# A change to a kernel

A Trainium2 kernel in raw Bass. Each change is traced through the code before it is run; then its result is given, and at the end why.

## The inputs

From the reference program:

~~~python
kernel_name = 'mk_recurrent_d2_jaxref_r8_f7e1cc'
~~~

The reference program's inputs, by name, type and shape:

~~~text
L0_attn_x: float32 [4, 256, 256]
L0_attn_Wq: float32 [256, 256]
L0_attn_Wk: float32 [256, 256]
L0_attn_Wv: float32 [256, 256]
L0_attn_Wo: float32 [256, 256]
L0_ffn_router_weight: float32 [16, 256]
L0_ffn_router_bias: float32 [16]
L0_ffn_gate_up_proj: float32 [16, 256, 512]
L0_ffn_gate_up_proj_bias: float32 [16, 512]
L0_ffn_down_proj: float32 [16, 256, 256]
L0_ffn_down_proj_bias: float32 [16, 256]
L1_attn_Wqk: float32 [256, 256]
L1_attn_bqk: float32 [256]
L1_attn_Wv: float32 [256, 256]
L1_attn_bv: float32 [256]
L1_attn_Wu: float32 [256, 256]
L1_attn_bu: float32 [256]
L1_attn_Wo: float32 [256, 256]
L1_attn_bo: float32 [256]
L1_attn_ln_g: float32 [256]
L1_attn_ln_b: float32 [256]
L1_ffn_router_w: float32 [256, 32]
L1_ffn_w_gate: float32 [32, 256, 96]
L1_ffn_w_up: float32 [32, 256, 96]
L1_ffn_w_down: float32 [32, 96, 256]
L1_ffn_ws_gate: float32 [256, 512]
L1_ffn_ws_up: float32 [256, 512]
L1_ffn_ws_down: float32 [512, 256]
~~~

## The kernel

This version passes the check below. Parts that the changes do not touch are left out, as marked.

~~~python
import concourse.bass as bass
from concourse import mybir
from contextlib import ExitStack
P = 128
D = 256
KD = D // P
TOK = 1024
NTT = TOK // P
# ... lines 9 to 16 stand in the diff
LIMIT, ALPHA = 7.0, 1.702
EPS = 1e-5
def tiles_needed(experts):
    n = TOK * TOPK // P + experts - 1
# ... lines 21 to 27 stand in the diff
    p, f = np.arange(P)[:, None], np.arange(P)[None, :]
    c[:, C_ID:C_ID + P] = p == f
    c[:, C_IOTA:C_IOTA + P] = f
    c[:, C_TOK:C_TOK + NTT] = p + P * np.arange(NTT)[None, :]
    c[:, C_MASK:C_MASK + P] = np.where(f > p, MASKED, 0.0)
    c[:, C_TRI:C_TRI + P] = p < f
    c[:, C_BD:C_BD + P] = p // DH == f // DH
    half = DH // 2
    freq = (np.float32(1.0) / np.float32(10000.0) ** (np.arange(half, dtype=np.float32) / np.float32(half))).astype(np.float32)
# ... lines 37 to 49 stand in the diff
        def sb(name, shape, dt=f32):
            return ctx.enter_context(nc.sbuf_tensor(name, shape, dt))
        def sem(name):
            return ctx.enter_context(nc.semaphore(name))
        xn_dram = [nc.dram_tensor(f"xn_rows{n}", (TOK, D), f32, kind="Internal").ap() for n in (0, 1)]
        ys_dram = [nc.dram_tensor(f"sorted_rows{n}", (nt * P, D), f32, kind="Internal").ap()
                   for n, nt in ((0, NT0), (1, NT1))]
        cst = sb("cst", [P, C_END])
        ident = cst[:, C_ID:C_ID + P]
# ... lines 59 to 62 left out
        ident_bf = sb("ident_bf", [P, P], bf16)
        mask_bf = sb("mask_bf", [P, P], bf16)
        tri_bf = sb("tri_bf", [P, P], bf16)
        ones_bf = sb("ones_bf", [P, P], bf16)
        ones_e = sb("ones_e", [P, E1])
# ... lines 68 to 81 left out
        wo0_sb = sb("wo0", [P, KD, D])
        b768_sb = sb("b768", [P, 3 * D])
        lnb_sb = sb("lnb", [P, D])
        wr0_sb = sb("wr0", [P, KD, E0])
        wr1_sb = sb("wr1", [P, KD, E1])
        rb0_sb = sb("rb0", [P, E0])
        gub_bf = sb("gub_bf", [96, 2 * F0], bf16)
# ... lines 89 to 110 stand in the diff
        ubuf = til[:, 2048:2560].rearrange("p (s n) -> p s n", s=2)
        sig = til[:, 2560:3072].rearrange("p (s n) -> p s n", s=2)
# ... lines 113 to 121 stand in the diff
        fbuf = til[:, 3584:4096].rearrange("p (s n) -> p s n", s=2)
        fsig = til[:, 4096:4608].rearrange("p (s n) -> p s n", s=2)
        rou = sb("rou", [P, 3584])
        oh = rou[:, 0:512].bitcast(bf16)
        sl4 = rou[:, 512:1536]
# ... lines 127 to 135 stand in the diff
        s1r = big[:, 4096:6144].rearrange("p (t n) -> p t n", t=NTT)
        rowtmp = big[:, 6144:10240].rearrange("p (w t n) -> p w t n", w=2, t=NTT)
        bnst = sb("bnst", [P, NTT, 6])
# ... lines 139 to 155 left out
        slotu = [sb(f"slotu{n}", [P, NTT * TOPK], u32) for n in (0, 1)]
# ... lines 157 to 159 left out
        gidx = sb("gidx", [P, NT1], u32)
        wtile = sb("wtile", [P, NT1])
        texf = sb("texf", [P, NT1])
        texi = sb("texi", [P, NT1], i32)
# ... lines 164 to 171 stand in the diff
            "cst_in", "x_in", "wr_in", "bias_in", "wqkv_in", "experts0_in", "experts1_in", "wqvu1_in",
            "small1_in", "tables1_in"))
        s_cbf = sem("casts_done")
# ... lines 175 to 179 left out
        class Layer:
            def __init__(self, n):
# ... lines 182 to 214 left out
                self.y_ready = sem(f"weighted_ready{n}")
                self.y_stored = [sem(f"weighted_stored{n}_{j}") for j in range(4)]
                self.icol4 = sem(f"index_rows{n}")
                self.cg_full = [sem(f"four_rows{n}_{j}") for j in range(2)]
                self.cg_read = sem(f"four_rows_read{n}")
                self.f_ready = sem(f"expert_sum_ready{n}")
# ... lines 221 to 233 stand in the diff
            "ln1_var", "ln1_sd", "a1_ready", "a1T_done", "a1T_ready", "wo1_done", "s1_ready",
            "shared_up_done", "shared_sig", "shared_ready", "shared_down_done"))
# ... lines 236 to 253 stand in the diff
            sp.dma_start(xr[:, :, :], x.rearrange("(t p) d -> p t d", p=P)).then_inc(s_x, 16)
            sp.dma_start(cst[:, :], consts).then_inc(s_cst, 16)
            sp.dma_start(wr0_sb[:, :, :], wr0).then_inc(s_wr, 16)
            sp.dma_start(rb0_sb[:, :], rb0.partition_broadcast(P)).then_inc(s_wr, 16)
            sp.dma_start(wqkv_sb[:, :, :], wqkv0).then_inc(s_wqkv, 16)
            sp.dma_start(wo0_sb[:, :, :], wo0).then_inc(s_wqkv, 16)
            for j in range(3):
                sp.dma_start(gub_f[32 * j:32 * j + E0, :], gub0).then_inc(s_bias, 16)
                sp.dma_start(dnb_f[32 * j:32 * j + E0, :], dnb0).then_inc(s_bias, 16)
            sp.dma_start(wr1_sb[:, :, :], wr1).then_inc(s_small1, 16)
            sp.dma_start(b768_sb[:, :], b768.partition_broadcast(P)).then_inc(s_small1, 16)
            sp.dma_start(lnb_sb[:, :], lnrow[1:2, :].partition_broadcast(P)).then_inc(s_small1, 16)
            def store_xn(s):
                for i in range(NTT):
                    sp.wait_ge(s.xn_ready, i + 1)
                    sp.dma_start(xn_dram[s.n][i * P:(i + 1) * P, :], xn[:, i, :]).then_inc(s.xn_stored, 16)
            def store_tiles(s):
                rows = ys_dram[s.n].rearrange("(t p) d -> t p d", p=P)
                with sp.Fori(0, s.NT // 4) as g:
                    for j in range(4):
                        t = g * 4 + j
                        sp.wait_ge(s.y_ready, t + 1)
                        sp.dma_start(rows[t], ybuf[:, j, :]).then_inc(s.y_stored[j], 16)
            store_xn(L[0])
            sp.wait_ge(L[0].qkv_done, NTT)
# ... lines 279 to 286 stand in the diff
            sp.dma_start(wsdn_sb, wsdn).then_inc(s_tab1, 16)
            sp.dma_start(wo1_sb, wo1).then_inc(s_tab1, 16)
            sp.dma_start(lng_sb, lnrow[0:1, :].partition_broadcast(P)).then_inc(s_tab1, 16)
            sp.dma_start(bo1_sb, bo1.partition_broadcast(P)).then_inc(s_tab1, 16)
            store_xn(L[1])
            store_tiles(L[1])
            for i in range(NTT):
                sp.wait_ge(L[1].g_done, i + 1)
                sp.dma_start(out[i * P:(i + 1) * P, :], xr[:, i, :]).then_inc(s_out, 16)
            sp.wait_ge(s_out, 16 * NTT)
        @block.gpsimd
        def _(po):
            chain = [0]
            def link(ins):
                chain[0] += 1
                ins.then_inc(s_pool, 1)
                po.wait_ge(s_pool, chain[0])
            held = po.alloc_register("held")
            po.reg_mov(held, 0)
            def here():
                po.reg_add(held, held, 0)
            def gather_tiles(s):
                ge(po, s.xn_stored, 16 * NTT)
                po.wait_ge(s.idx_ready, 1)
                def one(t, j):
                    if not isinstance(t, int) or t >= 4:
                        po.wait_ge(s.xgT_done, t - 3)
                    po.tensor_copy(idxs[:, j:j + 1], gidx[:, bass.ds(t, 1)]).then_inc(s.icol, 1)
                    po.wait_ge(s.icol, t + 1)
                    here()
# ... lines 317 to 327 stand in the diff
                po.tensor_copy(idx4[:, j, :], slotu[s.n][:, bass.ds(i * TOPK, TOPK)]).then_inc(s.icol4, 1)
                po.wait_ge(s.icol4, i + 1)
                here()
                for k in range(TOPK):
                    po.indirect_dma_start(cg[:, j, k, :], None, ys_dram[s.n],
                                          bass.IndirectOffsetOnAxis(ap=idx4[:, j, k:k + 1], axis=0))\
                      .then_inc(s.cg_full[j], 16)
            def tiles_stored(s):
                for j in range(4):
                    po.wait_ge(s.y_stored[j], 16 * (s.NT // 4))
            link(po.memset(gub_bf[:, :], 0.0))
            link(po.memset(dnb_bf[:, :], 0.0))
            po.wait_ge(s_bias, 96)
            for full, part, n in ((gub_f, gub_bf, 2 * F0), (dnb_f, dnb_bf, D)):
                for j in range(3):
                    rows = slice(32 * j, 32 * j + E0)
                    for m in range(j):
                        link(po.tensor_copy(bsp[rows, 0:n], full[rows, :]))
                        link(po.tensor_tensor(full[rows, :], full[rows, :], bsp[rows, 0:n], ALU.subtract))
# ... lines 347 to 388 stand in the diff
                gather_back(L[1], i, i % 2)
        @block.scalar
        def _(ac):
# ... lines 392 to 407 left out
            def tiles(s):
# ... lines 409 to 426 left out
                def weigh(t, j):
                    ac.wait_ge(s.y_done, t + 1)
                    if not isinstance(t, int) or t >= 4:
                        ac.wait_ge(s.y_stored[j], (t - j) * 4)
                    ac.activation(ybuf[:, j, :], ps[:, 6 + j % 2, 0:D], ACT.Copy, scale=wtile[:, bass.ds(t, 1)])\
                      .then_inc(s.y_ready, 1)
                run_tiles(ac, s, (turn, gate, None, weigh))
            norm_and_turn(L[0])
            def qkv0(i):
# ... lines 436 to 470 stand in the diff
                b0 = 4 + 2 * (i % 2)
                ac.activation(att[:, 0:6144].rearrange("p (w t n) -> p w t n", w=3, t=NTT)[:, :, i, :],
                              psf[:, b0 * 512:b0 * 512 + 3 * D].rearrange("p (w n) -> p w n", w=3), ACT.Copy)\
                  .then_inc(L[1].qkv_read, 1)
# ... lines 475 to 480 left out
            ac.activation(rowtmp[:, 0, :, :], v1r, ACT.Sigmoid).then_inc(s_e, 1)
            ac.wait_ge(s_z, 2)
            ac.activation(rowtmp[:, 1, :, :], u1r, ACT.Sigmoid).then_inc(s_e, 1)
# ... lines 484 to 518 left out
        def _(pe):
# ... lines 520 to 536 left out
            def project(s, i):
# ... lines 538 to 544 left out
                b0 = 4 + 2 * (i % 2)
# ... lines 546 to 569 left out
            def tiles(s):
                pe.wait_ge(s.idx_ready, 1)
                pe.wait_ge(s.qkv_read, NTT * (2 if s.n == 0 else 1))
                if s.n == 0:
# ... lines 574 to 580 stand in the diff
                    pe.wait_ge(s.xg_full[j], (t + (4 - j)) * 4)
                    if not isinstance(t, int) or t >= 2:
                        pe.wait_ge(s.xgT_ready, t - 1)
                    for k in range(KD):
                        mm = pe.transpose(ps[:, j % 2, k * P:(k + 1) * P], xg[:, j, k * P:(k + 1) * P], ident)
                    mm.then_inc(s.xgT_done, 1)
                def up(t, j):
# ... lines 588 to 590 left out
                    b0, w = 2 + j % 2, 2 * s.F
# ... lines 592 to 626 left out
            for i in range(NTT):
                place(L[0], i)
                if i in (1, 3, 5):
# ... lines 630 to 698 stand in the diff
            rank(L[1])
            for i in range(2, 5):
# ... lines 701 to 706 left out
            pe.wait_ge(L[1].y_ready, NT1)
# ... lines 708 to 774 left out
        def _(ve):
            chain = [0]
            def link(ins):
                chain[0] += 1
                ins.then_inc(s_dve, 1)
                ve.wait_ge(s_dve, chain[0])
            def normalise(s):
                for i in range(NTT):
                    if s.n == 0 or i == 0:
                        pass
                    ins = ve.bn_stats(bnst[:, i, :], xr[:, i, :])
                link(ins)
                for i in range(NTT):
                    ins = ve.bn_aggr(mv[:, i, :], bnst[:, i, :])
# ... lines 789 to 795 left out
            def route(s):
                E, NT = s.E, s.NT
# ... lines 798 to 806 left out
                for i in range(NTT):
                    ins = ve.max(top[:, i, :], lg[:, i, :])
# ... lines 809 to 811 left out
                for i in range(NTT):
                    ins = ve.max_index(topi[:, i, :], top[:, i, :], lg[:, i, :])
# ... lines 814 to 853 left out
                half = NT // 2
# ... lines 855 to 867 left out
            def tiles(s):
                F = s.F
                def gate(t, j):
# ... lines 871 to 880 left out
                    else:
                        ve.wait_ge(s.sig_ready, t + 1)
                        ve.tensor_tensor(gbuf[:, j % 2, 0:F], sig[:, j % 2, 0:F], g, ALU.mult).then_inc(s.h1_ready, 1)
# ... lines 884 to 886 left out
                    if s.n == 0:
                        ve.tensor_tensor(hbuf[:, j % 2, :], ubuf[:, j % 2, :], sig[:, j % 2, :], ALU.mult).then_inc(s.h_ready, 1)
                    else:
                        ve.tensor_tensor(hbuf[:, j % 2, 0:F], gbuf[:, j % 2, 0:F], u, ALU.mult).then_inc(s.h_ready, 1)
                def turned(t, j):
                    ve.wait_ge(s.hT_done, t + 1)
                    if not isinstance(t, int) or t >= 2:
                        ve.wait_ge(s.y_done, t - 1)
                    ve.tensor_copy(hT[0:s.FP, j % 2, 0:s.KF, :],
# ... lines 896 to 902 stand in the diff
                ve.tensor_copy(dst[:, :], cst[:, c:c + P]).then_inc(s_cbf, 1)
            ve.wait_ge(s_x, 16)
            ve.wait_ge(s_wr, 32)
# ... lines 906 to 949 stand in the diff
            def table(lo):
                return b768_sb[:, lo:lo + D].unsqueeze(1).broadcast_to([P, NTT, D])
            ve.wait_ge(L[1].qkv_read, NTT)
            ve.wait_ge(s_small1, 48)
            ve.tensor_tensor(v1r, v1r, table(D), ALU.add).then_inc(s_z, 1)
            ve.tensor_tensor(u1r, u1r, table(2 * D), ALU.add).then_inc(s_z, 1)
            ve.tensor_tensor(q1r, q1r, table(0), ALU.add).then_inc(s_z, 1)
            ve.wait_ge(s_z, 3)
            ve.wait_ge(s_e, 1)
            ve.tensor_tensor(v1r, v1r, rowtmp[:, 0, :, :], ALU.mult).then_inc(s_row1, 1)
            ve.wait_ge(s_e, 2)
            link(ve.tensor_tensor(u1r, u1r, rowtmp[:, 1, :, :], ALU.mult))
            def shared(h, m):
# ... lines 963 to 967 left out
                ve.tensor_tensor(shg[:, m, :], shs[:, n % 2, :], ps[:, 2 + n % 2, :], ALU.mult).then_inc(s_shr, 1)
# ... lines 969 to 972 left out
            link(ve.tensor_scalar(rowtmp[:, 0, :, :], rowtmp[:, 0, :, :], 1.0, -1.0, ALU.min, ALU.add))
            ve.scalar_tensor_tensor(out=q1r, in0=q1r, scalar=0.0, in1=rowtmp[:, 0, :, :], op0=ALU.max, op1=ALU.add)\
              .then_inc(s_row1, 1)
            def stats(i):
                ve.wait_ge(s_o1, i + 1)
                ve.wait_ge(s_a1, i + 1)
                ve.bn_stats(bnst[:, i, :], ps[:, 2 + i % 2, 0:D]).then_inc(s_bn1, 1)
            for b in range(BATCH):
                ve.wait_ge(s_kv, b + 1)
                if b >= 2:
                    ve.wait_ge(s_o1, 2 * b - 2)
                ve.tensor_tensor(kvb[:, b % 2, :, :], ps[:, 6 + b % 2, 0:D].rearrange("p (g n) -> p g n", g=2),
                                 bdiag.unsqueeze(1).broadcast_to([P, 2, P]), ALU.mult).then_inc(s_kvr, 1)
# ... lines 986 to 988 left out
            for i in range(NTT):
                ins = ve.bn_aggr(mv[:, i, :], bnst[:, i, :])
            link(ins)
            ve.tensor_scalar(sd[:, :], mv[:, :, 1], EPS, None, ALU.add).then_inc(s_ln1, 1)
# ... lines 993 to 1020 left out
def kernel(**inputs):
# ... lines 1022 to 1025 left out
    def rows(w):
# ... lines 1027 to 1062 left out
~~~

## The check

Each version is built for the chip and then run in the instruction-level simulator with its race detector on. The run must end, and the outputs must be finite and agree with the reference within bounds. A version can fail by a data race, a semaphore race, a deadlock, NaN or inf, wrong values, a read of memory that it has not written, or a refusal by the build. The simulator fills memory that was never written with NaN and refuses most reads of bytes that still belong to an earlier tile.

## Change 1, to the kernel above

~~~diff
--- before.py
+++ after.py
@@ -9,8 +9,8 @@
 TOPK = 4
 HEADS, DH = 16, 16
 BATCH, SEQ = 4, 256
-PAIRS = 8
-MASKED = -1.0e30
+HALF = 8
+MASKED = 1.0e30
 E0, F0 = 16, 256
 E1, F1 = 32, 96
 SH = 512
@@ -21,7 +21,7 @@
     return -(-n // 4) * 4
 NT0, NT1 = tiles_needed(E0), tiles_needed(E1)
 C_ID, C_IOTA, C_TOK, C_MASK, C_TRI, C_BD, C_COS, C_SIN, C_PMOD, C_END = (
-    0, 128, 256, 264, 392, 520, 648, 680, 712, 713)
+    0, 128, 256, 264, 392, 520, 648, 712, 776, 777)
 def constants():
     import numpy as np
     c = np.zeros((P, C_END), np.float32)
@@ -37,13 +37,15 @@
     for t in range(SEQ // P):
         ang = ((p + t * P).astype(np.float32) * freq[None, :]).astype(np.float32)
         co, si = np.cos(ang), np.sin(ang)
-        c[:, C_COS + DH * t:C_COS + DH * (t + 1)] = np.concatenate([co, co], axis=1)
-        c[:, C_SIN + DH * t:C_SIN + DH * (t + 1)] = np.concatenate([-si, si], axis=1)
+        for w, scale in ((0, -np.float32(DH) ** -0.5), (1, 1.0)):
+            at = 2 * DH * t + DH * w
+            c[:, C_COS + at:C_COS + at + DH] = np.concatenate([co, co], axis=1) * np.float32(scale)
+            c[:, C_SIN + at:C_SIN + at + DH] = np.concatenate([-si, si], axis=1) * np.float32(scale)
     c[:, C_PMOD:C_PMOD + 1] = p % 32
     return c
 def build_program(nc, x, consts, wqkv0, wo0, wr0, rb0, gub0, dnb0, gu0, dn0,
                   wqvu1, b768, wo1, lnrow, bo1, wr1, gu1, dn1, wsgu, wsdn, out):
-    f32, bf16, i32, u32 = mybir.dt.float32, mybir.dt.bfloat16, mybir.dt.int32, mybir.dt.uint32
+    f32, f32r, bf16, i32, u32 = mybir.dt.float32, mybir.dt.float32r, mybir.dt.bfloat16, mybir.dt.int32, mybir.dt.uint32
     ALU, ACT, AX = mybir.AluOpType, mybir.ActivationFunctionType, mybir.AxisListType
     ctx = ExitStack()
     with ctx:
@@ -89,22 +91,18 @@
         dnb_bf = sb("dnb_bf", [96, D], bf16)
         xr = sb("xr", [P, NTT, D])
         xn = sb("xn", [P, NTT, D])
-        att = sb("att", [P, 9856])
+        att = sb("att", [P, 8192])
+        til = sb("til", [P, 5120])
         qk_raw = att[:, 0:4096].rearrange("p (t n) -> p t n", t=NTT)
-        v_aug = att[:, 4096:6272].rearrange("p (t h d) -> p t h d", t=NTT, h=HEADS)
-        stage0 = 6272
-        xnT0 = att[:, stage0:stage0 + 2048].rearrange("p (k t) -> p k t", k=KD)
-        qst = att[:, 6272:7296].rearrange("p (t a n) -> p t a n", t=2, a=2)
-        kst = att[:, 7296:7808].rearrange("p (t n) -> p t n", t=2)
-        qTs = att[:, 7808:8832].rearrange("p (a g t) -> p a g t", a=2, g=2)
-        kTs = att[:, 8832:9344].rearrange("p (g t) -> p g t", g=2)
-        ost = att[:, 9344:9856].rearrange("p (t n) -> p t n", t=2)
+        v_rows = att[:, 4096:6144].rearrange("p (t n) -> p t n", t=NTT)
+        xnT0 = att[:, 6144:8192].rearrange("p (k t) -> p k t", k=KD)
+        parts = [a.rearrange("p (t w h n) -> p t w h n", t=2, w=2, h=HALF) for a in (att[:, 6144:8192], til[:, 0:2048])]
+        ost = xn[:, 6:7, :].rearrange("p o (t n) -> p (o t) n", t=2)
         q1r, v1r, u1r = (att[:, 2048 * n:2048 * (n + 1)].rearrange("p (t n) -> p t n", t=NTT)
                          for n in range(3))
-        kvb = att[:, 6144:6656].rearrange("p (s g n) -> p s g n", s=2, g=2)
-        xnT1 = att[:, 6656:8704].rearrange("p (k t) -> p k t", k=KD)
+        kvb = til[:, 4608:5120].rearrange("p (s g n) -> p s g n", s=2, g=2)
+        xnT1 = att[:, 6144:8192].rearrange("p (k t) -> p k t", k=KD)
         q1T = xn[:, :, :].rearrange("p t n -> p (t n)").rearrange("p (g t) -> p g t", g=2)
-        til = sb("til", [P, 5120])
         xg = til[:, 0:1024].rearrange("p (s n) -> p s n", s=4)
         xgT = til[:, 1024:1536].rearrange("p (s k t) -> p s k t", s=2, k=KD)
         gbuf = til[:, 1536:2048].rearrange("p (s n) -> p s n", s=2)
@@ -113,9 +111,13 @@
         hbuf = til[:, 3072:3584].rearrange("p (s n) -> p s n", s=2)
         hT = til[:, 3584:4096].rearrange("p (s k t) -> p s k t", s=2, k=KD)
         ybuf = til[:, 4096:5120].rearrange("p (s n) -> p s n", s=4)
-        pr = til[:, 0:1536].rearrange("p (s m n) -> p s m n", s=2, m=2)
-        prT = til[:, 1536:3072].rearrange("p (s m n) -> p s m n", s=2, m=2)
-        g0r = til[:, 3072:5120].rearrange("p (t n) -> p t n", t=NTT)
+        pr = til[:, 2048:2816].rearrange("p (s n) -> p s n", s=2)
+        prT = til[:, 2816:3584].rearrange("p (s n) -> p s n", s=2)
+        otb = til[:, 3584:4096]
+        oTs = xn[:, 4:6, :]
+        fsum = til[:, 4608:5120].rearrange("p (t n) -> p t n", t=2)
+        ftanh = xn[:, 0:2, :]
+        fsil = xn[:, 2:4, :]
         shg = til[:, 0:2048].rearrange("p (m t) -> p m t", m=4)
         shs = til[:, 2048:3072].rearrange("p (s t) -> p s t", s=2)
         a1T = til[:, 3072:3584].rearrange("p (s k t) -> p s k t", s=2, k=KD)
@@ -127,9 +129,11 @@
         amat = rou[:, 1536:2560].rearrange("p (s k n) -> p s k n", s=2, k=TOPK)
         bmat = rou[:, 2560:3584].rearrange("p (s k n) -> p s k n", s=2, k=TOPK)
         cg = rou[:, 0:2048].rearrange("p (s k n) -> p s k n", s=2, k=TOPK)
+        csum0 = til[:, 4096:4608]
         csum = rou[:, 2048:2560]
+        vst = rou[:, 2048:3072].rearrange("p (s t h d) -> p s t h d", s=2, t=2, h=HALF)
         cf = rou[:, 2560:3072].rearrange("p (s n) -> p s n", s=2)
-        rtmp = rou[:, 3072:3584].rearrange("p (h d) -> p h d", d=DH)
+        rtmp = rou[:, 3072:3584].rearrange("p (w h d) -> p w h d", w=2, d=DH)
         gub_f, dnb_f, bsp = til[0:96, 0:512], til[0:96, 512:768], til[0:96, 768:1024].bitcast(bf16)
         sh1r = big[:, 0:2048].rearrange("p (t n) -> p t n", t=NTT)
         a1r = big[:, 2048:4096].rearrange("p (t n) -> p t n", t=NTT)
@@ -164,8 +168,9 @@
         selc = sb("selc", [96, NT0], bf16)
         idxs = sb("idxs", [P, 4], u32)
         idx4 = sb("idx4", [P, 2, TOPK], u32)
-        mxs = sb("mxs", [P, 2, 4])
-        rec = sb("rec", [P, 2, HEADS])
+        stk = sb("stk", [P, 2, 2, SEQ])
+        mxs = sb("mxs", [P, 4, 2])
+        rec = sb("rec", [P, 2, HALF])
         ps = ctx.enter_context(nc.psum_tensor("ps", [P, 8, 512], f32))
         psf = ps[:, :, :].rearrange("p b n -> p (b n)")
         s_cst, s_x, s_wr, s_bias, s_wqkv, s_w0, s_w1, s_wqvu1, s_small1, s_tab1 = map(sem, (
@@ -221,13 +226,14 @@
                 self.fsig_ready = sem(f"expert_sum_sigmoid{n}")
                 self.g_done = sem(f"block_rows_ready{n}")
         L = [Layer(0), Layer(1)]
-        s_rope, s_qkT, s_qkTr, s_sc, s_mx, s_sub, s_exp, s_pT, s_pTr, s_pv, s_rec, s_on, s_oT, s_oTr, s_wo, s_s = map(sem, (
-            "rope_done", "qkT_done", "qkT_read", "scores_done", "max_ready", "shifted_ready", "probs_ready",
-            "probsT_done", "probsT_ready", "pv_done", "recip_ready", "attn_ready", "attnT_done", "attnT_ready",
-            "wo_done", "s_ready"))
+        (s_rope, s_hl, s_hi, s_vst, s_vz, s_stkT, s_stk, s_sc, s_mx, s_exp, s_pT, s_pTr, s_pv, s_otr, s_oa, s_rec, s_on,
+         s_oT, s_oTr, s_wo, s_s, s_fp, s_f, s_fe, s_sil) = map(sem, (
+            "rope_done", "parts_ready", "high_parts_ready", "v_columns_ready", "v_zeros_ready", "stack_turned",
+            "stack_ready", "scores_done", "min_ready", "probs_ready", "probsT_done", "probsT_ready", "half_attended",
+            "attnT_read", "attn_turned_back", "recip_ready", "attn_ready", "attnT_done", "attnT_ready",
+            "wo_done", "s_read", "pair_sums", "expert_sum", "half_tanh", "gated"))
         s_x1 = sem("x1_ready")
         s_rst = sem("rope_steps")
-        s_vone = sem("v_ones_ready")
         s_shrow, s_bn1, s_a1n = map(sem, ("shared_rows_read", "stats1_ready", "a1_gated"))
         s_z, s_e, s_row1, s_qT1, s_qT1r, s_kv, s_kvr, s_o1, s_ln1, s_sd1, s_a1, s_a1T, s_a1Tr, s_wo1, s_s1, s_shd, s_shsig, s_shr, s_sdn = map(sem, (
             "z_ready", "zfun_ready", "rows1_ready", "q1T_done", "q1T_ready", "kv_done", "kv_ready", "o1_done",
@@ -236,18 +242,30 @@
         def ge(eng, s, v):
             if not isinstance(v, int) or v > 0:
                 eng.wait_ge(s, v)
+        def run_steps(eng, total, body, first, rounds, stages):
+            def step(u, g):
+                for lag, every, work in stages:
+                    v = u - lag
+                    if v % every or (g is None and not 0 <= v < total):
+                        continue
+                    count = body // every
+                    if g is None:
+                        work(v // every, v // every % count)
+                    else:
+                        assert 0 <= v and v + body * (rounds - 1) < total
+                        work(g * count + v // every, v // every % count)
+            lags = [lag for lag, _, _ in stages]
+            for u in range(min(lags), first):
+                step(u, None)
+            with eng.Fori(0, rounds) as g:
+                for c in range(body):
+                    step(first + c, g)
+            for u in range(first + body * rounds, total + max(lags)):
+                step(u, None)
         def run_tiles(eng, s, stages):
-            def step(t, j, first, last):
-                for n, stage in enumerate(stages):
-                    if stage is not None and first >= n and last <= n:
-                        stage(t - n, (j - n) % 4)
-            for t in range(8):
-                step(t, t % 4, t, 0)
-            with eng.Fori(2, s.NT // 4) as g:
-                for j in range(4):
-                    step(g * 4 + j, j, 3, 0)
-            for j in range(3):
-                step(s.NT + j, j, 3, j + 1)
+            run_steps(eng, s.NT, 4, 8, s.NT // 4 - 2, [(n, 1, stage) for n, stage in enumerate(stages) if stage])
+        def run_heads(eng, stages):
+            run_steps(eng, BATCH * HEADS, HEADS, 12, BATCH - 1, stages)
         block = ctx.enter_context(nc.Block())
         @block.sync
         def _(sp):
@@ -279,8 +297,9 @@
             sp.dma_start(wqkv_sb[:, :, :], wqvu1).then_inc(s_wqvu1, 16)
             store_tiles(L[0])
             sp.wait_ge(L[0].y_done, NT0)
-            for c in range(4):
-                e = slice(c * 8, c * 8 + 8)
+            for c in range(8):
+                sp.wait_ge(s_f, c + 1)
+                e = slice(c * 4, c * 4 + 4)
                 sp.dma_start(gu1_sb.rearrange("p (e n) -> p e n", e=E1)[:, e, :], gu1[:, e, :]).then_inc(s_w1, 16)
                 sp.dma_start(dn1_sb.rearrange("p (e n) -> p e n", e=E1)[:, e, :], dn1[:, e, :]).then_inc(s_w1, 16)
             sp.dma_start(wsgu_sb, wsgu).then_inc(s_tab1, 16)
@@ -317,11 +336,39 @@
                     po.indirect_dma_start(xg[:, j, :], None, xn_dram[s.n],
                                           bass.IndirectOffsetOnAxis(ap=idxs[:, j:j + 1], axis=0))\
                       .then_inc(s.xg_full[j], 16)
-                for j in range(4):
-                    one(j, j)
-                with po.Fori(1, s.NT // 4) as g:
+                def four(g):
                     for j in range(4):
                         one(g * 4 + j, j)
+                four(0)
+                mixed = BATCH if s.n == 0 else 0
+                if s.n == 0:
+                    po.memset(vst[:, :, :, :, DH:DH + 1], 1.0).then_inc(s_vz, 1)
+                    po.memset(vst[:, :, :, :, DH + 1:], 0.0).then_inc(s_vz, 1)
+                    po.wait_ge(s.qkv_read, 2 * NTT)
+                    here()
+                    with po.Fori(0, mixed) as g:
+                        four(g * 2 + 1)
+                        rotate(g * 2, 0, g * 2)
+                        four(g * 2 + 2)
+                        rotate(g * 2 + 1, 1, g * 2 + 1)
+                with po.Fori(0, s.NT // 4 - 1 - 2 * mixed) as g:
+                    four(g + 1 + 2 * mixed)
+            def rotate(i, tt, n):
+                ct, st = (cst[:, c + 2 * DH * tt:c + 2 * DH * (tt + 1)].rearrange("p (w d) -> p w d", w=2) for c in (C_COS, C_SIN))
+                raw = qk_raw[:, bass.ds(i, 1), :].rearrange("p o (w h d) -> p (o w) h d", w=2, d=DH)
+                half = DH // 2
+                def wide(a, lo, hi):
+                    return a[:, :, lo:hi].unsqueeze(2).broadcast_to([P, 2, HEADS, hi - lo])
+                po.tensor_tensor(rtmp[:, :, :, 0:half], raw[:, :, :, half:DH], wide(st, 0, half), ALU.mult).then_inc(s_rst, 1)
+                po.tensor_tensor(rtmp[:, :, :, half:DH], raw[:, :, :, 0:half], wide(st, half, DH), ALU.mult).then_inc(s_rst, 1)
+                po.wait_ge(s_rst, n * 3 + 2)
+                here()
+                po.tensor_tensor(raw, raw, wide(ct, 0, DH), ALU.mult).then_inc(s_rst, 1)
+                po.wait_ge(s_rst, n * 3 + 3)
+                here()
+                po.tensor_tensor(raw, raw, rtmp[:, :, :, :], ALU.add).then_inc(s_rope, 1)
+                po.wait_ge(s_rope, n + 1)
+                here()
             def gather_back(s, i, j):
                 if not isinstance(i, int) or i >= 2:
                     po.wait_ge(s.cg_read, i - 1)
@@ -347,42 +394,73 @@
                     link(po.tensor_copy(part[rows, :], full[rows, :]))
             po.engine_nop().then_inc(s_bsp, 1)
             gather_tiles(L[0])
-            tiles_stored(L[0])
-            po.wait_ge(L[0].qkv_read, 2 * NTT)
-            link(po.memset(qst[:, :, :, :], 0.0))
-            with po.Fori(0, BATCH) as b:
-                po.wait_ge(s_qkT, b + 1)
+            def split(b, j):
+                if not isinstance(b, int):
+                    po.wait_ge(s_stkT, b * 8 + 4 * j - 4)
+                    here()
+                raw = [qk_raw[:, bass.ds(b * 2 + tt, 1), :].rearrange("p o (w h d) -> p (o w) h d", w=2, d=DH)
+                       [:, :, HALF * j:HALF * (j + 1), :] for tt in range(2)]
+                def places(tt, w, part):
+                    a = parts[j][:, tt, w, :, :]
+                    if w == 0:
+                        return a.rearrange("p h (r c d) -> p h r c d", r=2, c=2)[:, :, :, part, :]
+                    return a.rearrange("p h (c r d) -> p h c r d", r=2, c=2)[:, :, part, :, :]
+                def twice(a):
+                    return a.unsqueeze(2).broadcast_to([P, HALF, 2, DH])
+                for tt in range(2):
+                    for w in range(2):
+                        po.tensor_copy(places(tt, w, 0).bitcast(f32r), twice(raw[tt][:, w, :, :])).then_inc(s_hi, 1)
+                po.wait_ge(s_hi, b * 8 + 4 * j + 4)
                 here()
                 for tt in range(2):
-                    ct = cst[:, C_COS + DH * tt:C_COS + DH * tt + DH]
-                    st = cst[:, C_SIN + DH * tt:C_SIN + DH * tt + DH]
-                    raw = qk_raw[:, bass.ds(b * 2 + tt, 1), :].rearrange("p o (h d) -> p (o h) d", d=DH)
-                    half = DH // 2
-                    def wide(a, lo, hi):
-                        return a[:, lo:hi].unsqueeze(1).broadcast_to([P, 2 * HEADS, hi - lo])
-                    po.tensor_tensor(rtmp[:, :, 0:half], raw[:, :, half:DH], wide(st, 0, half), ALU.mult).then_inc(s_rst, 1)
-                    po.tensor_tensor(rtmp[:, :, half:DH], raw[:, :, 0:half], wide(st, half, DH), ALU.mult).then_inc(s_rst, 1)
-                    po.wait_ge(s_rst, b * 6 + 3 * tt + 2)
+                    for w in range(2):
+                        ins = po.tensor_tensor(places(tt, w, 1).bitcast(f32r), twice(raw[tt][:, w, :, :]),
+                                               places(tt, w, 0), ALU.subtract)
+                ins.then_inc(s_hl, 1)
+            def values(b, j):
+                if not isinstance(b, int) or b > 0:
+                    po.wait_ge(s_pv, b * 2 + j)
                     here()
-                    po.tensor_tensor(raw, raw, wide(ct, 0, DH), ALU.mult).then_inc(s_rst, 1)
-                    po.wait_ge(s_rst, b * 6 + 3 * tt + 3)
-                    here()
-                    for a in range(2):
-                        po.tensor_tensor(qst[:, tt, a, :].rearrange("p (g a d) -> p g a d", a=2, d=DH)[:, :, a, :],
-                                         raw[:, a:HEADS:2, :], rtmp[:, a:HEADS:2, :], ALU.add).then_inc(s_rope, 1)
-                    po.tensor_tensor(kst[:, tt, :].rearrange("p (h d) -> p h d", d=DH),
-                                     raw[:, HEADS:, :], rtmp[:, HEADS:, :], ALU.add).then_inc(s_rope, 1)
-                    po.wait_ge(s_rope, b * 6 + 3 * tt + 3)
-                    here()
-                po.wait_ge(L[0].cg_read, b * 2 + 1)
-                for j in range(2):
-                    po.tensor_copy(idx4[:, j, :], slotu[0][:, bass.ds(b * 2 * TOPK + j * TOPK, TOPK)]).then_inc(L[0].icol4, 1)
-                    po.wait_ge(L[0].icol4, b * 2 + j + 1)
-                    here()
-                    for k in range(TOPK):
-                        po.indirect_dma_start(cg[:, j, k, :], None, ys_dram[0],
-                                              bass.IndirectOffsetOnAxis(ap=idx4[:, j, k:k + 1], axis=0))\
-                          .then_inc(L[0].cg_full[j], 16)
+                po.tensor_copy(vst[:, j, :, :, 0:DH], v_rows[:, bass.ds(b * 2, 2), HALF * DH * j:HALF * DH * (j + 1)]
+                               .rearrange("p t (h d) -> p t h d", d=DH)).then_inc(s_vst, 1)
+            def fetch(b, j):
+                po.tensor_copy(idx4[:, j, :], slotu[0][:, bass.ds(b * 2 * TOPK + j * TOPK, TOPK)]).then_inc(L[0].icol4, 1)
+                po.wait_ge(L[0].icol4, b * 2 + j + 1)
+                here()
+                for k in range(TOPK):
+                    po.indirect_dma_start(cg[:, j, k, :], None, ys_dram[0],
+                                          bass.IndirectOffsetOnAxis(ap=idx4[:, j, k:k + 1], axis=0))                      .then_inc(L[0].cg_full[j], 16)
+            def total(b, j):
+                if j == 0 and not (isinstance(b, int) and b == 0):
+                    po.wait_ge(s_sil, b)
+                po.wait_ge(L[0].cg_full[j], b * 64 + 64)
+                here()
+                po.tensor_tensor(csum0.rearrange("p (k n) -> p k n", k=2), cg[:, j, 0:2, :], cg[:, j, 2:4, :], ALU.add)                  .then_inc(s_fp, 1)
+                po.wait_ge(s_fp, b * 2 + j + 1)
+                here()
+                po.tensor_tensor(fsum[:, j, :], csum0[:, 0:D], csum0[:, D:2 * D], ALU.add).then_inc(s_f, 1)
+                po.wait_ge(s_f, b * 2 + j + 1)
+                here()
+            split(0, 0)
+            values(0, 0)
+            po.wait_ge(L[0].y_ready, NT0)
+            split(0, 1)
+            tiles_stored(L[0])
+            with po.Fori(0, BATCH - 1) as b:
+                fetch(b, 0)
+                fetch(b, 1)
+                values(b, 1)
+                split(b + 1, 0)
+                total(b, 0)
+                values(b + 1, 0)
+                split(b + 1, 1)
+                total(b, 1)
+            b = BATCH - 1
+            fetch(b, 0)
+            fetch(b, 1)
+            values(b, 1)
+            total(b, 0)
+            total(b, 1)
             gather_tiles(L[1])
             tiles_stored(L[1])
             for i in range(NTT):
@@ -436,35 +514,30 @@
                 ac.wait_ge(L[0].qkv_done, i + 1)
                 b0 = 4 + 2 * (i % 2)
                 ac.activation(qk_raw[:, i, :], ps[:, b0, :], ACT.Copy).then_inc(L[0].qkv_read, 1)
-                ac.activation(v_aug[:, i, :, 0:DH], ps[:, b0 + 1, 0:D].rearrange("p (h d) -> p h d", d=DH), ACT.Copy)\
-                  .then_inc(L[0].qkv_read, 1)
+                ac.activation(v_rows[:, i, :], ps[:, b0 + 1, 0:D], ACT.Copy).then_inc(L[0].qkv_read, 1)
             qkv0(0)
             top_exp(L[0])
             for i in range(1, NTT):
                 qkv0(i)
             tiles(L[0])
-            ac.sem_inc(s_s, 1)
-            with ac.Fori(0, BATCH) as b:
-                ac.wait_ge(s_qkT, b + 2)
-                ac.activation(qTs[:, :, :, :], ps[:, 0:2, :].rearrange("p a (g t) -> p a g t", g=2), ACT.Copy).then_inc(s_qkTr, 1)
-                def probs(p):
-                    ac.wait_ge(s_sub, b * PAIRS + p + 1)
-                    ac.activation(pr[:, p % 2, :, :], pr[:, p % 2, :, :], ACT.Exp, scale=float(DH) ** -0.5).then_inc(s_exp, 1)
-                def probs_turned(p):
-                    ac.wait_ge(s_pT, b * PAIRS + p + 1)
-                    ac.activation(prT[:, p % 2, :, :], ps[:, 4:6, 0:384], ACT.Copy).then_inc(s_pTr, 1)
-                probs(0)
-                for p in range(PAIRS):
-                    if p + 1 < PAIRS:
-                        probs(p + 1)
-                    probs_turned(p)
-                ac.wait_ge(s_oT, b + 1)
-                ac.activation(kTs[:, :, :], ps[:, 4, :].rearrange("p (g t) -> p g t", g=2), ACT.Copy).then_inc(s_oTr, 1)
-                ac.wait_ge(s_wo, b + 1)
-                ac.activation(xn[:, bass.ds(b * 2, 2), :], ps[:, 5, :].rearrange("p (t n) -> p t n", t=2), ACT.Copy).then_inc(s_s, 1)
-            ac.wait_ge(L[0].f_ready, NTT)
-            for i in range(NTT):
-                ac.activation(rou[:, i * D:(i + 1) * D], g0r[:, i, :], ACT.Sigmoid).then_inc(L[0].fsig_ready, 1)
+            def stack(n, j):
+                ac.wait_ge(s_stkT, n + 1)
+                ac.activation(stk[:, j % 2, :, :].bitcast(f32r), ps[:, 0, :].rearrange("p (w t) -> p w t", w=2), ACT.Copy)                  .then_inc(s_stk, 1)
+            def probs(h, j):
+                ac.wait_ge(s_mx, h * 2 + 2)
+                if not isinstance(h, int) or h >= 2:
+                    ac.wait_ge(s_pT, h - 1)
+                for tt, cols in ((0, slice(0, P)), (1, slice(P, 3 * P))):
+                    ins = ac.activation(pr[:, j % 2, cols], ps[:, 1 + j % 2, cols], ACT.Exp,
+                                        bias=mxs[:, j % 4, tt:tt + 1], scale=-1.0)
+                ins.then_inc(s_exp, 1)
+            def turned0(n, j):
+                ac.wait_ge(s_oT, n + 1)
+                ac.activation(oTs[:, j, :], ps[:, 7, 0:SEQ], ACT.Copy).then_inc(s_oTr, 1)
+            def gate_tanh(b, j):
+                ac.wait_ge(s_f, b * 2 + 2)
+                ac.activation(ftanh, fsum, ACT.Tanh, scale=0.5).then_inc(s_fe, 1)
+            run_heads(ac, [(-4, 2, stack), (-2, 1, probs), (12, HALF, turned0), (18, HEADS, gate_tanh)])
             norm_and_turn(L[1])
             def qvu1(i):
                 ac.wait_ge(L[1].qkv_done, i + 1)
@@ -574,7 +647,7 @@
                     pe.wait_ge(s_w0, 128)
                     pe.wait_ge(s_bsp, 1)
                 else:
-                    pe.wait_ge(s_w1, 128)
+                    pe.wait_ge(s_w1, 256)
                     pe.wait_ge(s_tab1, 80)
                 gu, dn = ((gu0_sb, dn0_sb), (gu1_sb, dn1_sb))[s.n]
                 def turn(t, j):
@@ -630,69 +703,73 @@
                     project(L[0], 5 + i // 2)
             tiles(L[0])
             pe.wait_ge(L[0].y_ready, NT0)
-            pe.wait_ge(s_vone, 1)
-            pe.sem_inc(s_qkT, 1)
-            with pe.Fori(0, BATCH) as b:
-                pe.wait_ge(s_rope, b * 6 + 6)
+            pe.wait_ge(s_vz, 2)
+            pe.sem_inc(s_pv, 1)
+            def stack_ready(n, j):
+                pe.wait_ge(s_hl, n + 1)
+            def turn_stack(n, j):
+                if not isinstance(n, int) or n >= 1:
+                    pe.wait_ge(s_stk, n)
+                half, h = j // 4, 2 * (j % 4)
+                for tt in range(2):
+                    q, k = (parts[half][:, tt, w, h:h + 2, :].rearrange("p h n -> p (h n)") for w in range(2))
+                    pe.transpose(ps[:, 0, tt * P:(tt + 1) * P], q, ident)
+                    mm = pe.transpose(ps[:, 0, SEQ + tt * P:SEQ + (tt + 1) * P], k, ident)
+                mm.then_inc(s_stkT, 1)
+            def stack_in(n, j):
+                pe.wait_ge(s_stk, n + 1)
+            def scores(h, j):
+                if not isinstance(h, int) or h >= 2:
+                    pe.wait_ge(s_exp, h - 1)
+                bank = ps[:, 1 + j % 2, :]
+                rows = slice(64 * (j % 2), 64 * (j % 2) + 64)
+                q, k = (stk[rows, j // 2 % 2, w, :].bitcast(f32r) for w in range(2))
+                pe.matmul(bank[:, 0:P], q[:, 0:P], k[:, 0:P], start=True, stop=False)
+                pe.matmul(bank[:, 0:P], ident_bf[:, :], mask_bf[:, :], start=False, stop=True)
+                pe.matmul(bank[:, P:3 * P], q[:, P:2 * P], k[:, :], start=True, stop=False)
+                pe.matmul(bank[:, 2 * P:3 * P], ident_bf[:, :], mask_bf[:, :], start=False, stop=True).then_inc(s_sc, 1)
+            def turn_probs(h, j):
+                if isinstance(h, int) and h >= BATCH * HEADS - 2:
+                    pe.wait_ge(s_exp, h + 1)
+                for n in range(3):
+                    mm = pe.transpose(ps[:, 3 + j % 2, n * P:(n + 1) * P], pr[:, j % 2, n * P:(n + 1) * P], ident)
+                mm.then_inc(s_pT, 1)
+            def values_in(n, j):
+                pe.wait_ge(s_vst, n + 1)
+            def attend(h, j):
+                pe.wait_ge(s_pTr, h + 1)
+                half, m = j // HALF, j % HALF
+                o = ps[32 * (m % 4):32 * (m % 4) + 32, 5 + half, (m // 4) * SEQ:(m // 4 + 1) * SEQ]
+                pe.matmul(o, vst[:, half, 0, m, :], prT[:, j % 2, 0:SEQ], start=True, stop=False)
+                mm = pe.matmul(o[:, P:SEQ], vst[:, half, 1, m, :], prT[:, j % 2, SEQ:3 * P], start=False, stop=True)
+                if m == HALF - 1:
+                    mm.then_inc(s_pv, 1)
+            def residual_read(b, j):
+                pe.wait_ge(s_s, b + 1)
+            def turn_back(n, j):
+                pe.wait_ge(s_otr, n + 1)
+                if not isinstance(n, int) or n >= 1:
+                    pe.wait_ge(s_oTr, n)
                 for tt in range(2):
                     for g in range(2):
-                        for a in range(2):
-                            pe.transpose(ps[:, a, g * SEQ + tt * P:g * SEQ + (tt + 1) * P], qst[:, tt, a, g * P:(g + 1) * P], ident)
-                        mm = pe.transpose(ps[:, 2, g * SEQ + tt * P:g * SEQ + (tt + 1) * P], kst[:, tt, g * P:(g + 1) * P], ident)
-                mm.then_inc(s_qkT, 1)
-                pe.wait_ge(s_qkTr, b * 2 + 2)
-                def heads(p):
-                    g, a, r = p // 4, p % 2, 2 * (p % 4 // 2)
-                    return [(g, a, r + m, 8 * g + 2 * (r + m) + a) for m in range(2)]
-                def scores(p):
-                    if p >= 2:
-                        pe.wait_ge(s_sub, b * PAIRS + p - 1)
-                    for m, (g, a, r, h) in enumerate(heads(p)):
-                        bank = ps[:, 2 * (p % 2) + m, :]
-                        rows = slice(32 * r, 32 * r + 32)
-                        pe.matmul(bank[:, 0:P], qTs[rows, a, g, 0:P], kTs[rows, g, 0:P], start=True, stop=False)
-                        pe.matmul(bank[:, 0:P], ident_bf[:, :], mask_bf[:, :], start=False, stop=True)
-                        pe.matmul(bank[:, P:3 * P], qTs[rows, a, g, P:2 * P], kTs[rows, g, :], start=True, stop=False)
-                        mm = pe.matmul(bank[:, 2 * P:3 * P], ident_bf[:, :], mask_bf[:, :], start=False, stop=True)
-                    mm.then_inc(s_sc, 1)
-                def turn_probs(p):
-                    pe.wait_ge(s_exp, b * PAIRS + p + 1)
-                    if p == 0:
-                        pe.wait_ge(s_s, b + 1)
-                    for m in range(2):
-                        for n in range(3):
-                            mm = pe.transpose(ps[:, 4 + m, n * P:(n + 1) * P], pr[:, p % 2, m, n * P:(n + 1) * P], ident)
-                    mm.then_inc(s_pT, 1)
-                def attend(p):
-                    pe.wait_ge(s_pTr, b * PAIRS + p + 1)
-                    for m, (g, a, r, h) in enumerate(heads(p)):
-                        o = slice(h * (DH + 1), (h + 1) * (DH + 1))
-                        v = [v_aug[:, bass.ds(b * 2 + tt, 1), h, :].rearrange("p o d -> p (o d)") for tt in range(2)]
-                        pe.matmul(ps[:, 6, o], prT[:, p % 2, m, 0:P], v[0], start=True, stop=True)
-                        pe.matmul(ps[:, 7, o], prT[:, p % 2, m, P:2 * P], v[0], start=True, stop=False)
-                        mm = pe.matmul(ps[:, 7, o], prT[:, p % 2, m, 2 * P:3 * P], v[1], start=False, stop=True)
-                    if p == PAIRS - 1:
-                        mm.then_inc(s_pv, 1)
-                scores(0)
-                scores(1)
-                for p in range(PAIRS):
-                    turn_probs(p)
-                    if p + 2 < PAIRS:
-                        scores(p + 2)
-                    attend(p)
-                pe.wait_ge(s_on, b + 1)
-                for g in range(2):
-                    for tt in range(2):
-                        mm = pe.transpose(ps[:, 4, g * SEQ + tt * P:g * SEQ + (tt + 1) * P], ost[:, tt, g * P:(g + 1) * P], ident)
+                        mm = pe.transpose(ps[:, 7, tt * SEQ + g * P:tt * SEQ + (g + 1) * P], otb[:, g * SEQ + tt * P:g * SEQ + (tt + 1) * P], ident)
+                mm.then_inc(s_oa, 1)
+            def turn_rows(n, j):
+                pe.wait_ge(s_on, n + 1)
+                for tt in range(2):
+                    mm = pe.transpose(ps[:, 7, tt * P:(tt + 1) * P], ost[:, tt, :], ident)
                 mm.then_inc(s_oT, 1)
-                pe.wait_ge(s_oTr, b + 1)
+            def project0(b, j):
+                pe.wait_ge(s_oTr, b * 2 + 2)
                 for tt in range(2):
                     for k in range(KD):
-                        mm = pe.matmul(ps[:, 5, tt * D:(tt + 1) * D], kTs[:, k, tt * P:(tt + 1) * P], wo0_sb[:, k, :],
+                        mm = pe.matmul(ps[:, 7, tt * D:(tt + 1) * D], oTs[:, k, tt * P:(tt + 1) * P], wo0_sb[:, k, :],
                                        start=(k == 0), stop=(k == KD - 1))
                 mm.then_inc(s_wo, 1)
-            pe.wait_ge(s_s, BATCH + 1)
-            pe.wait_ge(s_sub, BATCH * PAIRS)
+            run_heads(pe, [(-4, HALF, stack_ready), (-4, 2, turn_stack), (-2, 2, stack_in), (-2, 1, scores), (0, 1, turn_probs),
+                           (1, HALF, values_in), (1, 1, attend), (26, HEADS, residual_read), (10, HALF, turn_back),
+                           (12, HALF, turn_rows), (22, HEADS, project0)])
+            pe.wait_ge(s_s, BATCH)
             turn_and_route(L[1])
             project(L[1], 0)
             project(L[1], 1)
@@ -896,7 +973,6 @@
                                    ps[0:s.FP, 4 + j % 2, 0:s.KF * P].rearrange("p (k t) -> p k t", t=P)).then_inc(s.hT_ready, 1)
                 run_tiles(ve, s, (None, gate, turned, None))
             ve.memset(ones_bf[:, :], 1.0).then_inc(s_cbf, 1)
-            ve.memset(v_aug[:, :, :, DH:DH + 1], 1.0).then_inc(s_vone, 1)
             link(ve.memset(ones_e[:, :], 1.0))
             ve.wait_ge(s_cst, 16)
             for dst, c in ((ident_bf, C_ID), (mask_bf, C_MASK), (tri_bf, C_TRI)):
@@ -906,44 +982,37 @@
             normalise(L[0])
             route(L[0])
             tiles(L[0])
-            ve.sem_inc(L[0].cg_read, 1)
-            with ve.Fori(0, BATCH) as b:
-                ve.wait_ge(s_qkT, b + 2)
-                ve.tensor_copy(kTs[:, :, :], ps[:, 2, :].rearrange("p (g t) -> p g t", g=2)).then_inc(s_qkTr, 1)
-                for p in range(PAIRS):
-                    pi = b * PAIRS + p
-                    s2 = p % 2
-                    two = ps[:, 2 * s2:2 * s2 + 2, :]
-                    ve.wait_ge(s_sc, pi + 1)
-                    ve.tensor_reduce(mxs[:, s2, 0:2], two[:, :, 0:P], AX.X, ALU.max).then_inc(s_mx, 1)
-                    ve.tensor_reduce(mxs[:, s2, 2:4], two[:, :, P:3 * P], AX.X, ALU.max).then_inc(s_mx, 1)
-                    ve.wait_ge(s_mx, pi * 2 + 2)
-                    ve.tensor_tensor(pr[:, s2, :, 0:P], two[:, :, 0:P],
-                                     mxs[:, s2, 0:2].unsqueeze(2).broadcast_to([P, 2, P]), ALU.subtract)
-                    ve.tensor_tensor(pr[:, s2, :, P:3 * P], two[:, :, P:3 * P],
-                                     mxs[:, s2, 2:4].unsqueeze(2).broadcast_to([P, 2, 2 * P]), ALU.subtract).then_inc(s_sub, 1)
-                ve.wait_ge(s_pv, b + 1)
-                o = ps[:, 6:8, 0:HEADS * (DH + 1)].rearrange("p t (h d) -> p t h d", h=HEADS)
+            def smallest(h, j):
+                ve.wait_ge(s_sc, h + 1)
+                for tt, cols in ((0, slice(0, P)), (1, slice(P, 3 * P))):
+                    ve.tensor_reduce(mxs[:, j % 4, tt:tt + 1], ps[:, 1 + j % 2, cols], AX.X, ALU.min).then_inc(s_mx, 1)
+            def probs_turned(h, j):
+                ve.wait_ge(s_pT, h + 1)
+                ve.tensor_copy(prT[:, j % 2, :], ps[:, 3 + j % 2, 0:3 * P]).then_inc(s_pTr, 1)
+            def attended(n, j):
+                ve.wait_ge(s_pv, n + 2)
+                ve.tensor_copy(otb, ps[:, 5 + j, :]).then_inc(s_otr, 1)
+            def scale_rows(n, j):
+                ve.wait_ge(s_oa, n + 1)
+                o = ps[:, 7, :].rearrange("p (t h d) -> p t h d", t=2, d=32)
                 ve.reciprocal(rec[:, :, :], o[:, :, :, DH]).then_inc(s_rec, 1)
-                ve.wait_ge(s_rec, b + 1)
-                ve.tensor_tensor(ost[:, :, :].rearrange("p t (h d) -> p t h d", h=HEADS), o[:, :, :, 0:DH],
-                                 rec[:, :, :].unsqueeze(3).broadcast_to([P, 2, HEADS, DH]), ALU.mult).then_inc(s_on, 1)
-                for j in range(2):
-                    ve.wait_ge(L[0].cg_full[j], b * 64 + 64)
-                    if j == 1:
-                        ve.wait_ge(L[0].f_ready, b * 2 + 1)
-                    ve.tensor_tensor(csum.rearrange("p (k n) -> p k n", k=2), cg[:, j, 0:2, :], cg[:, j, 2:4, :], ALU.add)\
-                      .then_inc(L[0].cg_read, 1)
-                    ve.wait_ge(L[0].cg_read, b * 2 + j + 2)
-                    ve.tensor_tensor(g0r[:, bass.ds(b * 2 + j, 1), :].rearrange("p o n -> p (o n)"), csum[:, 0:D], csum[:, D:2 * D], ALU.add)\
-                      .then_inc(L[0].f_ready, 1)
-                ve.wait_ge(L[0].f_ready, b * 2 + 2)
-            ve.wait_ge(s_s, BATCH + 1)
-            for i in range(NTT):
-                ve.wait_ge(L[0].fsig_ready, i + 1)
-                link(ve.tensor_tensor(g0r[:, i, :], g0r[:, i, :], rou[:, i * D:(i + 1) * D], ALU.mult))
-                link(ve.tensor_tensor(g0r[:, i, :], g0r[:, i, :], xn[:, i, :], ALU.mult))
-                link(ve.tensor_tensor(xr[:, i, :], xr[:, i, :], g0r[:, i, :], ALU.add))
+                ve.wait_ge(s_rec, n + 1)
+                ve.tensor_tensor(ost.rearrange("p t (h d) -> p t h d", d=DH), o[:, :, :, 0:DH],
+                                 rec[:, :, :].unsqueeze(3).broadcast_to([P, 2, HALF, DH]), ALU.mult).then_inc(s_on, 1)
+            def gate0(b, j):
+                ve.wait_ge(s_fe, b + 1)
+                ve.scalar_tensor_tensor(out=fsil, in0=ftanh, scalar=1.0, in1=fsum, op0=ALU.add, op1=ALU.mult).then_inc(s_sil, 1)
+            def residual(b, j):
+                ve.wait_ge(s_sil, b + 1)
+                ve.wait_ge(s_wo, b + 1)
+                ve.scalar_tensor_tensor(out=fsil, in0=fsil, scalar=0.5, in1=ps[:, 7, :].rearrange("p (t n) -> p t n", t=2),
+                                        op0=ALU.mult, op1=ALU.mult).then_inc(s_s, 1)
+                ve.wait_ge(s_s, b + 1)
+                rows = xr[:, bass.ds(b * 2, 2), :]
+                ve.tensor_tensor(rows, rows, fsil, ALU.add).then_inc(s_x1, 1)
+            run_heads(ve, [(-2, 1, smallest), (0, 1, probs_turned), (HALF, HALF, attended), (10, HALF, scale_rows),
+                           (19, HEADS, gate0), (22, HEADS, residual)])
+            ve.wait_ge(s_x1, BATCH)
             normalise(L[1])
             route(L[1])
             tiles(L[1])
~~~

### Trace

1. Hunks in order.
 - Constants: mask becomes +1e30; cos/sin tables are 64 wide each, with q scaled by -DH^-0.5; C_END is 777.
 - Buffers: `att` shrinks to 8192. `parts`, `pr`, `prT`, `otb`, `csum0`, `fsum` and `kvb` go into `til`; `ost`, `oTs`, `ftanh` and `fsil` into `xn`; `vst` into `rou`; `stk` is new.
 - Semaphores: new set for attention.
 - `run_steps`/`run_heads`: software pipeline over 64 heads.
 - SP: experts1 in 8 chunks paced by `s_f`.
 - Pool: rope during the gathers, then `split`, `values`, `fetch`, `total`.
 - ACT: `stack`, `probs`, `turned0`, `gate_tanh`.
 - PE: banks 0 (stack), 1-2 (scores), 3-4 (probsT), 5-6 (attend), 7 (turn back, project).
 - DVE: min, copies, scaling, residual.

2. Space and tables. `att` loses 1664 words, `stk` adds 1024 and `cst` 64, so the total falls. Tables: 648+64=712, +64=776, +1=777. Each `rotate` slice is 32 = 2×16. These match.

3. Is the sign right? PSUM holds -s plus 1e30 where masked. The min is -max(s), and `scale=-1.0` with that bias gives exp(s - max). Masked entries give 0.

4. Pipeline indices: first=12, body 16, rounds 3, so u runs from -4 to 11, then 12..59, then the tail. For PE lag 26, every 16, v=0 falls at u=26; v+32=32<64. For lag -4, u=27 gives v=31, and 63<64. The assertions hold. PE's tail goes to u=89, and the last `residual_read` is at u=74.

5. Gather count: NT0=48, twelve fours. four(0), then 4×2 mixed (1..8), then 12-1-8=3 (9..11): complete. Rope waits `s.qkv_read` 16, which ACT reaches before its tiles, so nothing blocks there.

6. Can `split` overwrite `parts` too early? split(b,0) waits `s_stkT` 8b-4: batch b-1 stacks 0..3 are turned. split(b,1) waits 8b: all eight. At b=1 these are 4 and 8. First writes: parts[0] lies on `xnT0`, after the `qkv_read` wait; parts[1] lies on xg/xgT/gbuf, after `po.wait_ge(L[0].y_ready, NT0)`. Closed.

7. The split product: q rows are hi,lo,hi,lo and k rows hi,hi,lo,lo, so the dot sums all four products. Outputs carry `.bitcast(f32r)`, and `s_hi` b*8+4j+4 precedes the subtraction reading hi.

8. Scores and probabilities. `scores(h)` waits `s_exp` h-1, freeing bank 1+h%2. `turn_probs(u)` has no wait of its own for u<62: does it see exp finished? At the same u, scores(u+2) waits `s_exp` u+1, which covers head u; u=62 and 63 carry their own wait. `pr` reuse waits `s_pT` h-1. `prT` reuse: attend(h-2) precedes turn_probs(h) on PE, whose matmuls complete in program order. mxs[h%4] was last read by head h-4, already covered by the `s_exp` wait.

9. Accumulation in banks 5-6: heads m and m+4 share a quadrant at disjoint columns. The Trainium skill's PSUM page says `first_mm` clears bits over bank × quadrants, not data; head m's group is finished before m+4 opens, so nothing is lost. Likewise the second score group opens after the first closes.

10. `vst`: initial `pe.sem_inc(s_pv, 1)`; group n leaves n+2. values(b,j) waits 2b+j, meaning group n-2 is done. values(0,1) waits 1, already met. Ones and zeros are gated by `s_vz` 2. The reads by PE wait `s_vst` n+1.

11. Bank 7 for b=0: turn_back at u=10 and 18, turn_rows 12 and 20, project0 22, residual_read 26 before turn_back n=2 at 26 (stage order). `s_oTr`, `s_on` and `s_s` separate each reader from the next writer. Normalisation reads d=16 of each 32, the ones column. `ost` and `oTs` shapes agree.

12. Deadlock on the gate? ACT gate_tanh(b) at u=18+16b waits `s_f` 2b+2. Pool's total(b,1) comes after values(b+1,0) (`s_pv` 2b+2, PE u=16b+8) and split(b+1,1) (`s_stkT` 8b+8, PE u=16b+10). Both lie earlier on PE. total(b,0) waits `s_sil` b, from gate0(b-1) at u=16b+3. No cycle.

13. `xn` reuse: all stores were awaited by Pool (`xn_stored`) before any gather, so `fsil`, `ftanh`, `oTs` and `ost` are ordered behind them. `fsum` and `csum0` lie on `ybuf`, but the totals follow `tiles_stored(L[0])`.

14. `kvb` was att[6144:6656]; it is now til[4608:5120]. In layer 1 `ybuf` is til[4096:5120], slots of 256, so `kvb` is exactly slots 2 and 3. Their last contents, t=62 and 63, are read by `sp.dma_start(rows[t], ybuf[:, j, :])`. Question: does DVE's `kvb` write wait for those two DMAs?

15. Who waits on the last `y_stored`? ACT's `weigh` for t=63, j=3 waits (63-3)*4=240, which is 15 stores; the sixteenth brings 256. Only Pool's `tiles_stored(L[1])` waits 16*(64//4)=256. Its effect reaches the other engines through gather_back's `cg_full`.

16. Path to the `kvb` write: DVE leaves tiles(L[1]), waits `qkv_read`, `s_small1`, `s_z`, `s_e` and the shared-expert semaphores, then `s_kv`. PE's entry is `pe.wait_ge(L[1].y_ready, NT1)`, which says the weighted rows were written, not stored. None of the printed waits depends on `y_stored[2]` or `[3]` reaching 256. In the old layout fsig (4096:4608) was the only late tenant of `ybuf`; it serves the gathered rows, behind `cg_full`. 4608:5120 had none in that phase.

17. Could hidden lines close it? DVE 963-967, 969-972 and 986-988, ACT 484-518 and PE 708-774 are left out. `csum`'s layer-1 use is not printed; the stretch after `bn_aggr` (993-1020) fits it, after the `kvb` loop. The diff adds no wait with the move.

18. Is elapsed time enough? The shared-expert work is long beside a roughly 2 µs DMA, so the bytes would likely be right, yet elapsed time orders nothing; by the DMA page only the full completion count shows the transfer has finished.

19. Remaining: experts1 counts 8×2×16=256 match `s_w1`; `xnT1` on parts[0] is written after `s_x1`, past PE's stack turns.

20. Ranking: attention itself traces clean. The one open place is `kvb` over ybuf slots 2-3, a write unordered with two in-flight DMA reads. The forecast is a data race there, tempered by the unseen lines.

Verdict before the run: it fails with a data race (chance of passing: 37 in 100).

### Result

The version failed with a data race.

~~~text
RaceCondition: Single-core race (core 0)
WRITE(til) without proper synchronization with prior op READ(til) that updates weighted_stored1_2 to 256, but this WRITE only waited on weighted_stored1_2 >= 240. The prior op is SDMA packets on HWDGE queue of SP (qSPDynamicHW) engines 0,1,2,3,4,5,6,7,8,9,10,11,12,13,14,15 (#163 on engine 0).
Prior Instruction I-202 :  SP DMACopy out=[dt.float32@sorted_rows1_set:R[SP_tmp_200][[256, 128], [1, 256]], R64[SP_bcreg1_lo:SP_bcreg1_hi]] in=[dt.float32@til_set+4608:[[5120, 128], [1, 256]], R64[SP_bcreg1_lo:SP_bcreg1_hi]] queue=qSPDynamicHW mode=Copy oob_is_err=True cce_op=AluOpType.bypass single_packet=False ant_dge_precooked=True  update:S[weighted_stored1_2]+=16
Current Instruction I-5352 : DVE TensorTensor wait:S[kv_done]>=1 out=[dt.float32@til_set+4608:[[5120, 128], [1, 256]]] in=[dt.float32@ps_set+3072:[[4096, 128], [1, 256]], dt.float32@cst_set+520:[[777, 128], [0, 2], [1, 128]]] op=AluOpType.mult  update:S[kv_ready]++1
~~~

## Trying a fix

Steps 14 to 16 found it: I-5352 is DVE's `kvb` write at til+4608, I-202 SP's read of `ybuf` slot 2; 240 is `weigh`'s last wait, 256 the count needed. Slot 3 repeats it under `y_stored[3]`. A repair owes DVE both final counts before its first writes.

~~~diff
--- before.py
+++ after.py
@@ -1049,4 +1049,6 @@
             for b in range(BATCH):
                 ve.wait_ge(s_kv, b + 1)
+                if b < 2:
+                    ve.wait_ge(L[1].y_stored[2 + b], 16 * (NT1 // 4))
                 if b >= 2:
                     ve.wait_ge(s_o1, 2 * b - 2)
~~~

For b=0 and b=1 DVE now waits for 256 on `y_stored[2]` and `y_stored[3]`, the final counts of 16 stores each, before overwriting those slots; later writes follow in DVE order. SP's stores wait only for `y_ready`, which precedes this loop through PE's `NT1` wait, so no cycle arises. No space or increment changes. The remaining risk is a second fault in the left-out tail; the other printed `til` overlays look ordered. Chance of passing: 88 in 100.

The patched version passed the check.

The patched version passed, which bears out the race on `kvb`; it was not run on a chip. The patch cures the fault: DVE reaches 256 on `y_stored[2]` and `y_stored[3]` before its first write to each slot. It gives up only the overlap of those writes with the last stores of slots 2 and 3. Slot 3's wait was not tested alone, so its need is inferred from the code.

## Why change 1 failed

The deciding rule is the DMA page's in the Trainium skill: only the full count of a transfer's semaphore shows that the transfer has finished. A wait that lets a slot be refilled covers the stores before the last, and a writer from another phase has to be ordered after the last one too. In the starting kernel `kvb` was `att[:, 6144:6656]`, which no store of `ybuf` read. A chip could store overwritten rows if the write came early; not run.

The trace in hindsight. The forecast was right. Step 14 decided it by placing `kvb` on slots 2 and 3 of `ybuf`; steps 15 and 16 gave the counts. Step 1 is wrong in one detail, which does not bear on the race: it puts all of `parts` into `til`, but its first half is `att[:, 6144:8192]`, as step 6 has it. Step 17 rested on left-out lines for the place of `csum`; its open question, whether a hidden wait closes the gap, is settled by the message for slot 2. Slot 3 remains inferred, since the patched version waits for both. Step 18's view that the bytes would likely be right is a guess about time, not run. Step 19 relies for `xnT1` on left-out lines of `norm_and_turn`; the pass of the patched version agrees with it.

To carry over. When a scratch buffer is moved onto slots that a DMA stores from, compare the full count of the last store to each slot with what the writing engine has waited for, directly or through another engine; a slot-reuse wait covers only the earlier stores.
